# A change to a kernel

A Trainium2 kernel in Tile. Each change is traced through the code before it is run; then its result is given, and at the end why.

## The inputs

From the reference program:

~~~python
kernel_name = 'mk_adj_resnorm_d4_adj_256_8a2271'
~~~

The reference program's inputs, by name, type and shape:

~~~text
x: float32 [128, 64, 256]
adj: float32 [128, 64, 64]
nodemask: float32 [128, 64]
L0_gnn_W1: float32 [5, 256, 512]
L0_gnn_b1: float32 [5, 512]
L0_gnn_W2: float32 [5, 512, 256]
L0_gnn_b2: float32 [5, 256]
L0_gnn_fusion_w: float32 [5]
L1_gnn_W: float32 [256, 256]
L1_gnn_b: float32 [256]
L2_gnn_W: float32 [256, 256]
L2_gnn_conv_w: float32 [4]
L2_gnn_conv_b: float32 [1]
L3_gnn_weight: float32 [5, 256, 256]
L3_gnn_w_ih: float32 [768, 256]
L3_gnn_w_hh: float32 [768, 256]
L3_gnn_b_ih: float32 [768]
L3_gnn_b_hh: float32 [768]
~~~

## The kernel

This version passes the check below.

~~~python
from contextlib import ExitStack
import numpy as np
import concourse.bass as bass
import concourse.tile as tile
from concourse import mybir
from concourse._compat import with_exitstack
F32 = mybir.dt.float32
AF = mybir.ActivationFunctionType
ALU = mybir.AluOpType
AX = mybir.AxisListType
PSUM = bass.MemoryType.PSUM
B, N, D, HID, L = 128, 64, 256, 512, 5
NG, NJ = 5, 25
GROUPS = [
    list(range(25)),
    [0, 1, 2, 3, 4, 5, 6, 7, 8],
    [0, 9, 10, 11, 12, 13, 14],
    [6, 7, 8, 12, 13, 14],
    [3, 4, 5, 9, 10, 11],
]
CB = 8
H = CB * N // 2
NCH = B // CB
NP = CB // 2
SB = 16
NS = B // SB
RUNS = [[(0, 25)], [(0, 9)], [(0, 1), (9, 6)], [(6, 3), (12, 3)], [(3, 3), (9, 3)]]
TILES = [(0, 4 * i, 4) for i in range(4)] + [(1, 8 * i, 8) for i in range(2)] + [(g, 0, SB) for g in (2, 3, 4)]
NT = len(TILES)
TROWS = [n * len(GROUPS[g]) for g, _, n in TILES]
TR = max(TROWS)
TOFF = [sum(TROWS[:t]) for t in range(NT)]
NC0 = sum(TROWS)
EPS_LN = 1e-5
@with_exitstack
def gnn_stack(
    ctx: ExitStack,
    tc: tile.TileContext,
    x: bass.AP,
    adj: bass.AP,
    maskT: bass.AP,
    w1: bass.AP,
    b1T: bass.AP,
    w2: bass.AP,
    b2: bass.AP,
    fusion_w: bass.AP,
    l1w: bass.AP,
    l1b: bass.AP,
    l2wT: bass.AP,
    conv_w: bass.AP,
    conv_b: bass.AP,
    wlT: bass.AP,
    wihT: bass.AP,
    whhT: bass.AP,
    bihT: bass.AP,
    bhhT: bass.AP,
    c_ident: bass.AP,
    c_pair: bass.AP,
    c_block0: bass.AP,
    c_eye0: bass.AP,
    out: bass.AP,
):
    nc = tc.nc
    wp = ctx.enter_context(tc.tile_pool(name="wp", bufs=1))
    small = ctx.enter_context(tc.tile_pool(name="small", bufs=4))
    dram = ctx.enter_context(tc.tile_pool(name="dram", bufs=1, space=bass.MemoryType.DRAM))
    def const(src, shape, name, eng=None, pool=wp):
        t = pool.tile(shape, F32, name=name)
        (eng or nc.sync).dma_start(t, src)
        return t
    def spread(src, n, name, pool=wp):
        return const(bass.AP(tensor=src.tensor, offset=src.offset, ap=[[0, 128], [1, n]]), [128, n], name, pool=pool)
    def inv_sqrt(v, n, p, name):
        z = small.tile([p, n], F32, name=name + "z")
        nc.vector.tensor_scalar(z, v, 0.0, None, op0=ALU.is_equal)
        s = small.tile([p, n], F32, name=name + "s")
        nc.vector.tensor_add(s, v, z)
        r = small.tile([p, n], F32, name=name + "r")
        nc.gpsimd.tensor_tensor(r, s, mhalf[:p, :n], ALU.pow)
        o = small.tile([p, n], F32, name=name + "o")
        nc.vector.scalar_tensor_tensor(o, v, 0.0, r, op0=ALU.not_equal, op1=ALU.mult)
        return o
    def layernorm(y):
        st = small.tile([128, NP, 6], F32, name="st")
        mv = small.tile([128, NP, 2], F32, name="mv")
        for p in range(NP):
            nc.vector.bn_stats(st[:, p, :], y[:, p, :])
            nc.vector.bn_aggr(mv[:, p, :], st[:, p, :])
        ve = small.tile([128, NP], F32, name="ve")
        nc.vector.tensor_scalar(ve, mv[:, :, 1], EPS_LN, None, op0=ALU.add)
        rs = small.tile([128, NP], F32, name="rs")
        nc.gpsimd.tensor_tensor(rs, ve, mhalf[:, :NP], ALU.pow)
        for p in range(NP):
            nc.vector.tensor_scalar(
                y[:, p, :], y[:, p, :], mv[:, p, 0:1], rs[:, p : p + 1], op0=ALU.subtract, op1=ALU.mult
            )
    def interleave(*gens):
        gens = list(gens)
        while gens:
            for g in list(gens):
                try:
                    next(g)
                except StopIteration:
                    gens.remove(g)
    xv = x.rearrange("(c p two) n d -> c (two n) p d", p=NP, two=2)
    av = adj.rearrange("(c p two) n m -> c (two n) p m", p=NP, two=2)
    ov = out.rearrange("(c p two) n d -> c (two n) p d", p=NP, two=2)
    mhalf = wp.tile([128, NT], F32, name="mhalf")
    nc.vector.memset(mhalf, -0.5)
    x1 = [dram.tile([128, NP, D], F32, name=f"x1_{c}") for c in range(NCH)]
    with ExitStack() as c0:
        w0 = c0.enter_context(tc.tile_pool(name="w0", bufs=1))
        work = c0.enter_context(tc.tile_pool(name="work0", bufs=1))
        pt = c0.enter_context(tc.tile_pool(name="pt0", bufs=8, space=PSUM))
        def psum(name):
            return pt.tile([128, 512], F32, tag="pt", name=name)
        a0 = [w0.tile([TR, NT, NJ], F32, name=f"a0_{i}") for i in range(2)]
        for t in a0:
            nc.vector.memset(t, 0.0)
        A0 = w0.tile([TR, NT, TR], F32, name="A0")
        nc.gpsimd.memset(A0, 0.0)
        def load0(s):
            xg = work.tile([TR, NT, D], F32, name="xg", bufs=2)
            for t, (g, b0, nb) in enumerate(TILES):
                b = slice(s * SB + b0, s * SB + b0 + nb)
                row = 0
                for f, n in RUNS[g]:
                    rows = slice(row, row + nb * n)
                    row += nb * n
                    col = 0
                    for fc, m in RUNS[g]:
                        nc.sync.dma_start(a0[s % 2][rows, t, col : col + m], adj[b, f : f + n, fc : fc + m])
                        col += m
                    nc.sync.dma_start(xg[rows, t, :], x[b, f : f + n, :])
            xt = []
            for c in (2 * s, 2 * s + 1):
                t = work.tile([128, NP, D], F32, name="xt0", bufs=4)
                nc.sync.dma_start(t, xv[c])
                xt.append(t)
            return a0[s % 2], xg, xt
        loaded = {0: load0(0)}
        ident = const(c_ident, [128, 128], "ident", nc.scalar)
        eye0 = const(c_eye0, [TR, NT, NJ], "eye0", nc.scalar, w0)
        block0 = const(c_block0, [TR, 4, TR], "block0", nc.scalar, w0)
        b1 = const(b1T, [128, NG * 4], "b1", nc.scalar, w0)
        W1 = w0.tile([128, NG, 2, HID], F32, name="W1")
        W2 = w0.tile([128, NG, 4, D], F32, name="W2")
        for g in range(NG):
            nc.scalar.dma_start(W1[:, g], w1[g].rearrange("(k p) e -> p k e", p=128))
            nc.gpsimd.dma_start(W2[:, g], w2[g].rearrange("(k p) e -> p k e", p=128))
        b2c = const(b2.rearrange("g (k p) -> p (g k)", p=128), [128, NG * 2], "b2", pool=w0)
        fw = spread(fusion_w, NG, "fw", w0)
        fm = small.tile([128, 1], F32, name="fm")
        nc.vector.tensor_reduce(fm, fw, AX.X, ALU.max, negate=True)
        fe = small.tile([128, NG], F32, name="fe")
        nc.scalar.activation(fe, fw, AF.Exp, bias=fm)
        fs = small.tile([128, 1], F32, name="fs")
        nc.vector.reduce_sum(fs, fe, axis=AX.X)
        fr = small.tile([128, 1], F32, name="fr")
        nc.vector.reciprocal(fr, fs)
        gw = w0.tile([128, NG], F32, name="gw")
        nc.vector.tensor_scalar(gw, fe, fr, None, op0=ALU.mult)
        gb2 = w0.tile([128, NG, 2], F32, name="gb2")
        nc.vector.tensor_mul(gb2, b2c.rearrange("p (g k) -> p g k", k=2), gw[:, :, None].to_broadcast([128, NG, 2]))
        F = w0.tile([128, 2, SB, N], F32, name="fusedT")
        nc.gpsimd.memset(F, 0.0)
        ready = {}
        def prep(s):
            a, xg, xt = loaded.pop(s)
            ae = work.tile([TR, NT, NJ], F32, name="ae", bufs=1)
            nc.vector.tensor_add(ae, a, eye0)
            deg = small.tile([TR, NT], F32, name="deg")
            nc.vector.tensor_reduce(deg, ae, AX.X, ALU.add)
            dinv = inv_sqrt(deg, NT, TR, "d0")
            nc.vector.tensor_mul(ae, ae, dinv[:, :, None].to_broadcast([TR, NT, NJ]))
            yield
            for ts, r, nb, n, m in ((slice(0, 4), 100, 4, 25, 0), (slice(4, 6), 72, 8, 9, 1)):
                w = ts.stop - ts.start
                nc.vector.tensor_mul(
                    A0[:r, ts, :r].rearrange("p t (b n) -> p t b n", n=n),
                    ae[:r, ts, None, :n].to_broadcast([r, w, nb, n]),
                    block0[:r, None, m, :r].rearrange("p t (b n) -> p t b n", n=n).to_broadcast([r, w, nb, n]),
                )
            for t in range(6, NT):
                r, m, o, c = TROWS[t], 2 if t == 6 else 3, 0, 0
                for _, n in RUNS[TILES[t][0]]:
                    nc.vector.tensor_mul(
                        A0[:r, t, o : o + SB * n].rearrange("p (b n) -> p b n", n=n),
                        ae[:r, t, None, c : c + n].to_broadcast([r, SB, n]),
                        block0[:r, m, o : o + SB * n].rearrange("p (b n) -> p b n", n=n),
                    )
                    o, c = o + SB * n, c + n
            yield
            AT = work.tile([TR, NT, TR], F32, name="AT0", bufs=2)
            for t0 in range(0, NT, 4):
                n = min(4, NT - t0)
                p = psum("pT")[:TR, : n * TR].rearrange("p (t n) -> p t n", t=n)
                for t in range(n):
                    nc.tensor.transpose(p[:, t, :], A0[:, t0 + t, :], ident[:TR, :TR])
                nc.vector.tensor_mul(
                    AT[:, t0 : t0 + n, :], p, dinv[:, t0 : t0 + n, None].to_broadcast([TR, n, TR])
                )
            yield
            ag0 = work.tile([128, 2, NC0], F32, name="ag0", bufs=2)
            half = TOFF[4]
            for ts, o, w in ((range(4), 0, half), (range(4, NT), half, NC0 - half)):
                for k in range(2):
                    p = psum("pa0")
                    for t in ts:
                        r = TROWS[t]
                        nc.tensor.matmul(
                            p[:, TOFF[t] - o : TOFF[t] - o + r], xg[:r, t, k * 128 : (k + 1) * 128], AT[:r, t, :r],
                            start=True, stop=True,
                        )
                    nc.scalar.copy(ag0[:, k, o : o + w], p[:, :w])
                yield
            ready[s] = AT, ag0, xt
        def groups(s):
            AT, ag0, xt = ready.pop(s)
            hgs, s2s = {}, {}
            def at(g):
                ts = [t for t in range(NT) if TILES[t][0] == g]
                return ts, TOFF[ts[0]], sum(TROWS[t] for t in ts)
            def hidden(g):
                _, o, w = at(g)
                hg = work.tile([128, 4, w], F32, name="hg0" if g == 0 else "hg", bufs=1 if g == 0 else 2)
                for e in range(4):
                    p = psum("ph")[:, :w]
                    for k in range(2):
                        nc.tensor.matmul(
                            p, W1[:, g, k, e * 128 : (e + 1) * 128], ag0[:, k, o : o + w], start=k == 0, stop=k == 1
                        )
                    nc.scalar.activation(hg[:, e, :], p, AF.Relu, bias=b1[:, g * 4 + e : g * 4 + e + 1])
                hgs[g] = hg
            def support(g):
                ts, o, w = at(g)
                hg, s2 = hgs.pop(g), []
                for u in range(0, len(ts), 2):
                    tu = ts[u : u + 2]
                    p = psum("ps").rearrange("p (t d) -> p t d", t=2)
                    r = TROWS[tu[0]]
                    for h, t in enumerate(tu):
                        for e in range(4):
                            nc.tensor.matmul(
                                p[:r, h, :], hg[:, e, TOFF[t] - o : TOFF[t] - o + r], W2[:, g, e, :],
                                start=e == 0, stop=e == 3,
                            )
                    sv = work.tile([TR, 2, D], F32, name="s2", bufs=3)
                    nc.scalar.copy(sv[:r, : len(tu), :], p[:r, : len(tu), :])
                    s2 += [sv[:r, h, :] for h in range(len(tu))]
                s2s[g] = s2
            def add(g):
                ts, o, w = at(g)
                s2 = s2s.pop(g)
                z = None if g == 0 else work.tile([128, 2, 144], F32, name="z0", bufs=2)
                for k in range(2):
                    p = psum("po")[:, :w]
                    for u, t in enumerate(ts):
                        r = TROWS[t]
                        nc.tensor.matmul(
                            p[:, TOFF[t] - o : TOFF[t] - o + r], s2[u][:, k * 128 : (k + 1) * 128], AT[:r, t, :r],
                            start=True, stop=True,
                        )
                    nc.scalar.activation(
                        F[:, k, :, 0:NJ] if g == 0 else z[:, k, :w],
                        p.rearrange("p (b n) -> p b n", n=NJ) if g == 0 else p,
                        AF.Relu, bias=gb2[:, g, k : k + 1], scale=gw[:, g : g + 1],
                    )
                if g:
                    o = 0
                    for f, n in RUNS[g]:
                        v = F[:, :, :, f : f + n]
                        nc.vector.tensor_add(v, v, z[:, :, o : o + SB * n].rearrange("p k (b n) -> p k b n", n=n))
                        o += SB * n
            for i in range(NG + 2):
                for f, g in ((hidden, i), (support, i - 1), (add, i - 2)):
                    if 0 <= g < NG:
                        f(g)
                        yield
            ready[s, "x"] = xt
        def residual(s):
            for c, xt in zip((2 * s, 2 * s + 1), ready.pop((s, "x"))):
                for t in range(NP // 2):
                    p = psum("pse").rearrange("p (q d) -> p q d", q=2)
                    for h in range(2):
                        b = (c % 2) * CB + 4 * t + 2 * h
                        for k in range(2):
                            nc.tensor.transpose(
                                p[:, h, k * 128 : (k + 1) * 128], F[:, k, b : b + 2, :].rearrange("p b n -> p (b n)"),
                                ident,
                            )
                    nc.vector.tensor_add(xt[:, 2 * t : 2 * t + 2, :], p, xt[:, 2 * t : 2 * t + 2, :])
                yield
                layernorm(xt)
                nc.sync.dma_start(x1[c], xt)
                yield
        for _ in prep(0):
            pass
        for s in range(NS):
            beside = []
            if s:
                beside.append(residual(s - 1))
            if s + 1 < NS:
                loaded[s + 1] = load0(s + 1)
                beside.append(prep(s + 1))
            interleave(*beside, groups(s))
        interleave(residual(NS - 1))
    work = ctx.enter_context(tc.tile_pool(name="work", bufs=1))
    pg = ctx.enter_context(tc.tile_pool(name="pg", bufs=5, space=PSUM))
    pt = ctx.enter_context(tc.tile_pool(name="pt", bufs=3, space=PSUM))
    def psum(name):
        return pt.tile([128, 512], F32, tag="pt", name=name)
    def load(c):
        a64 = work.tile([128, NP, N], F32, name="a64", bufs=2)
        nc.sync.dma_start(a64, av[c])
        xt = work.tile([128, NP, D], F32, name="xt", bufs=5)
        nc.sync.dma_start(xt, x1[c])
        return a64, xt
    loaded = {0: load(0), 1: load(1)}
    pair = const(c_pair, [128, 2, N], "pair", nc.scalar)
    cw = spread(conv_w, 4, "cw")
    cb = spread(conv_b, 1, "cb")
    l1bs = spread(l1b, D, "l1bs")
    L1W = const(l1w.rearrange("(k p) e -> p k e", p=128), [128, 2, D], "L1W")
    L2W = const(l2wT.rearrange("(k p) e -> p k e", p=128), [128, 2, D], "L2W")
    bih = const(bihT, [128, 6], "bih")
    bhh = const(bhhT, [128, 6], "bhh")
    mask = const(maskT, [128, B // 2], "mask")
    brz = wp.tile([128, 4], F32, name="brz")
    nc.vector.tensor_add(brz, bih[:, 0:4], bhh[:, 0:4])
    cI = wp.tile([128, 3, 128], F32, name="cI")
    for k in range(3):
        nc.vector.tensor_scalar(cI[:, k, :], ident, cw[:, k : k + 1], None, op0=ALU.mult)
    V = [wp.tile([128, 3, 7, 128], F32, name=f"V{l}") for l in range(L)]
    WHH = wp.tile([128, 3, 7, 128], F32, name="WHH")
    def factors(w, w21):
        nc.vector.tensor_add(w[:, 4, :], w21, w[:, 3, :])
        nc.gpsimd.tensor_sub(w[:, 6, :], w[:, 0, :], w21)
        nc.vector.tensor_sub(w[:, 5, :], w[:, 4, :], w[:, 0, :])
        nc.vector.tensor_sub(w[:, 2, :], w[:, 1, :], w[:, 5, :])
    def fold():
        st = work.tile([128, 4, 2, D], F32, tag="RZ", name="ih", bufs=2)
        whh = work.tile([128, 2, 3 * D], F32, tag="NI", name="whh", bufs=2)
        for q in range(3):
            nc.gpsimd.dma_start(st[:, q], wihT[:, q * D : (q + 1) * D].rearrange("(k p) e -> p k e", p=128))
        nc.gpsimd.dma_start(whh, whhT.rearrange("(k p) e -> p k e", p=128))
        wl = work.tile([128, 4, 2, D], F32, tag="RZ", name="wl", bufs=2)
        wls = [wl[:, l] for l in range(4)] + [st[:, 3]]
        for l in range(L):
            nc.gpsimd.dma_start(wls[l], wlT[l].rearrange("(k p) e -> p k e", p=128))
        yield
        for q in range(3):
            o = q * D
            nc.scalar.copy(WHH[:, q, 0:2, :], whh[:, :, o : o + 128])
            nc.scalar.copy(WHH[:, q, 3, :], whh[:, 1, o + 128 : o + D])
            factors(WHH[:, q], whh[:, 0, o + 128 : o + D])
            yield
        for l in range(L):
            for q in range(3):
                p = psum("pf").rearrange("p (j e) -> p j e", j=2)
                for j in range(2):
                    for k in range(2):
                        nc.tensor.matmul(
                            p[:, j, :], wls[l][:, k, j * 128 : (j + 1) * 128], st[:, q, k, :], start=k == 0, stop=k == 1
                        )
                w = V[l][:, q]
                nc.scalar.copy(w[:, 0:2, :], p[:, :, 0:128])
                nc.scalar.copy(w[:, 3, :], p[:, 1, 128:256])
                w21 = work.tile([128, 128], F32, name="w21", bufs=2)
                nc.scalar.copy(w21, p[:, 0, 128:256])
                factors(w, w21)
                yield
    def sums(a, name):
        t = work.tile([128, 4, H], F32, tag="T" + name, name="T" + name, bufs=2)
        nc.gpsimd.tensor_sub(t[:, 0, :], a[:, 0, H:], a[:, 0, :H])
        nc.gpsimd.tensor_sub(t[:, 1, :], a[:, 1, H:], t[:, 0, :])
        nc.gpsimd.tensor_sub(t[:, 3, :], a[:, 1, :H], t[:, 1, :])
        nc.gpsimd.tensor_sub(t[:, 2, :], a[:, 1, H:], a[:, 0, H:])
        return t
    def products(bank, i, sides):
        first = i in (1, 5, 6, 7)
        n = len(sides[0])
        for g, side in enumerate(sides):
            for m, (w, q, a, t) in enumerate(side):
                rhs = {1: a[:, 0, :H], 2: a[:, 1, :H], 3: a[:, 1, H:], 4: t[:, 3, :], 5: t[:, 0, :], 6: t[:, 1, :], 7: t[:, 2, :]}[i]
                nc.tensor.matmul(
                    bank[:, g, :], w[:, q, i - 1, :], rhs, start=first and g == 0 and m == 0, stop=m == n - 1,
                    skip_group_check=True,
                )
    def two_gates(C, sides, name):
        a, b, c, d = (
            pg.tile([128, 2, H], F32, tag="pg", name=f"p{s}{name}") for s in "abcd"
        )
        u2 = work.tile([128, 2, H], F32, name="u2", bufs=2)
        u3 = work.tile([128, 2, H], F32, name="u3", bufs=2)
        products(a, 1, sides)
        products(b, 6, sides)
        nc.scalar.copy(u2, a)
        nc.vector.tensor_add(u2, b, u2)
        products(c, 7, sides)
        nc.vector.tensor_add(u3, c, u2)
        products(d, 5, sides)
        nc.vector.tensor_add(C[:, :, 1, H:], d, u3)
        products(a, 2, sides)
        products(c, 4, sides)
        nc.vector.tensor_add(C[:, :, 1, :H], c, u2)
        products(d, 3, sides)
        nc.vector.tensor_add(C[:, :, 0, H:], d, u2)
        return a
    def gather(src, m, name, tag="ag"):
        a = work.tile([128, 2, NP * 128], F32, tag=tag, name=name, bufs=2 if tag == "agg" else 1)
        for k in range(2):
            p = psum("pa")
            for q in range(NP):
                nc.tensor.matmul(
                    p[:, q * 128 : (q + 1) * 128], src[:, q, k * 128 : (k + 1) * 128], m[:, q, :], start=True, stop=True
                )
            nc.scalar.copy(a[:, k, :], p)
        return a
    state = {}
    def mid(c):
        a64, xt = loaded.pop(c)
        Ab = work.tile([128, NP, 128], F32, name="Ab", bufs=1)
        nc.vector.tensor_mul(
            Ab.rearrange("p q (b m) -> p q b m", b=2),
            a64[:, :, None, :].to_broadcast([128, NP, 2, N]),
            pair[:, None, :, :].to_broadcast([128, NP, 2, N]),
        )
        A01 = work.tile([128, NP, 128], F32, name="A01", bufs=4)
        nc.vector.tensor_scalar(A01, Ab, 0.0, None, op0=ALU.not_equal)
        rsum = small.tile([128, NP], F32, name="rsum")
        nc.vector.tensor_reduce(rsum, a64, AX.X, ALU.add)
        rdeg = small.tile([128, NP], F32, name="rdeg")
        nc.vector.tensor_scalar(rdeg, rsum, 1.0, None, op0=ALU.add)
        rinv = small.tile([128, NP], F32, name="rinv")
        nc.vector.tensor_scalar(rinv, rsum, 1e-9, None, op0=ALU.add)
        nc.vector.reciprocal(rinv, rinv)
        dinv1 = inv_sqrt(rdeg, NP, 128, "d1")
        A1 = work.tile([128, NP, 128], F32, name="A1", bufs=1)
        nc.vector.tensor_add(A1, Ab, ident[:, None, :].to_broadcast([128, NP, 128]))
        nc.vector.tensor_mul(A1, A1, dinv1[:, :, None].to_broadcast([128, NP, 128]))
        nc.vector.tensor_mul(Ab, Ab, rinv[:, :, None].to_broadcast([128, NP, 128]))
        yield
        AT1 = work.tile([128, NP, 128], F32, name="AT1", bufs=1)
        p = psum("pT1").rearrange("p (q n) -> p q n", q=NP)
        for q in range(NP):
            nc.tensor.transpose(p[:, q, :], A1[:, q, :], ident)
        nc.vector.tensor_mul(AT1, p, dinv1[:, :, None].to_broadcast([128, NP, 128]))
        poly = work.tile([128, NP, 128], F32, tag="poly", name="poly3", bufs=2)
        p = psum("pT2").rearrange("p (q n) -> p q n", q=NP)
        for q in range(NP):
            nc.tensor.transpose(p[:, q, :], Ab[:, q, :], ident)
        nc.vector.scalar_tensor_tensor(
            poly, p, cw[:, 3:4], cI[:, 2, None, :].to_broadcast([128, NP, 128]), op0=ALU.mult, op1=ALU.add
        )
        yield
        ag = gather(xt, AT1, "ag1")
        for k in (1, 0):
            p = psum("pp").rearrange("p (q n) -> p q n", q=NP)
            for q in range(NP):
                nc.tensor.matmul(p[:, q, :], Ab[:, q, :], poly[:, q, :], start=True, stop=True)
            poly = work.tile([128, NP, 128], F32, tag="poly", name=f"poly{k}", bufs=2)
            nc.vector.tensor_add(poly, p, cI[:, k, None, :].to_broadcast([128, NP, 128]))
        yield
        for u in range(NP // 2):
            p = psum("pd").rearrange("p (q d) -> p q d", q=2)
            for h in range(2):
                q = 2 * u + h
                for k in range(2):
                    nc.tensor.matmul(
                        p[:, h, :], ag[:, k, q * 128 : (q + 1) * 128], L1W[:, k, :], start=k == 0, stop=k == 1
                    )
            nc.vector.tensor_add(xt[:, 2 * u : 2 * u + 2, :], p, xt[:, 2 * u : 2 * u + 2, :])
        nc.vector.tensor_add(xt, xt, l1bs[:, None, :].to_broadcast([128, NP, D]))
        layernorm(xt)
        yield
        ag = gather(xt, poly, "ag2")
        yield
        for u in range(NP // 2):
            p = psum("pd").rearrange("p (q d) -> p q d", q=2)
            for h in range(2):
                q = 2 * u + h
                for k in range(2):
                    nc.tensor.matmul(
                        p[:, h, :], ag[:, k, q * 128 : (q + 1) * 128], L2W[:, k, :], start=k == 0, stop=k == 1
                    )
            v = work.tile([128, 2, D], F32, name="v", bufs=1)
            nc.scalar.activation(v, p, AF.Identity, bias=cb)
            nc.vector.scalar_tensor_tensor(v, v, 0.2, v, op0=ALU.mult, op1=ALU.max)
            nc.vector.tensor_add(xt[:, 2 * u : 2 * u + 2, :], v, xt[:, 2 * u : 2 * u + 2, :])
        layernorm(xt)
        state[c] = (xt, A01)
        yield
    def back(c):
        xt, A01 = state.pop(c)
        hT = work.tile([128, 2, NP * 128], F32, tag="hT", name="hT", bufs=4)
        for k in range(2):
            p = psum("pT3")
            for q in range(NP):
                nc.tensor.transpose(p[:, q * 128 : (q + 1) * 128], xt[:, q, k * 128 : (k + 1) * 128], ident)
            nc.scalar.copy(hT[:, k, :], p)
        agg = gather(xt, A01, "agg", "agg")
        th, ta = sums(hT, "h"), sums(agg, "a")
        yield
        for l in range(L):
            hn = work.tile([128, 2, NP * 128], F32, tag="hT", name="hn", bufs=4)
            RZ = work.tile([128, 2, 2, NP * 128], F32, tag="RZ", name="RZ", bufs=2)
            p = two_gates(RZ, [[(WHH, q, hT, th), (V[l], q, agg, ta)] for q in (0, 1)], "rz")
            for q in range(2):
                nc.scalar.activation(RZ[:, q, 0, :H], p[:, q, :], AF.Sigmoid, bias=brz[:, 2 * q : 2 * q + 1])
            for q in range(2):
                nc.scalar.activation(RZ[:, q, 1, :], RZ[:, q, 1, :], AF.Sigmoid, bias=brz[:, 2 * q + 1 : 2 * q + 2])
                nc.scalar.activation(RZ[:, q, 0, H:], RZ[:, q, 0, H:], AF.Sigmoid, bias=brz[:, 2 * q : 2 * q + 1])
            yield
            NI = work.tile([128, 2, 2, NP * 128], F32, tag="NI", name="NI", bufs=2)
            p = two_gates(NI, [[(V[l], 2, agg, ta)], [(WHH, 2, hT, th)]], "n")
            n, d = NI[:, 1], RZ[:, 0]
            for j, f, i, h in (
                (0, slice(0, H), p[:, 0, :], p[:, 1, :]),
                (1, slice(0, 2 * H), NI[:, 0, 1, :], n[:, 1, :]),
                (0, slice(H, 2 * H), NI[:, 0, 0, H:], n[:, 0, H:]),
            ):
                nc.vector.scalar_tensor_tensor(
                    n[:, j, f], h, bhh[:, 4 + j : 5 + j], RZ[:, 0, j, f], op0=ALU.add, op1=ALU.mult
                )
                nc.vector.tensor_add(n[:, j, f], i, n[:, j, f])
            for j in (1, 0):
                nc.scalar.activation(n[:, j, :], n[:, j, :], AF.Tanh, bias=bih[:, 4 + j : 5 + j])
                nc.gpsimd.tensor_sub(d[:, j, :], hT[:, j, :], n[:, j, :])
                nc.vector.tensor_mul(d[:, j, :], d[:, j, :], RZ[:, 1, j, :])
                nc.vector.tensor_add(hn[:, j, :], d[:, j, :], n[:, j, :])
            hT = hn
            if l < L - 1:
                th = sums(hT, "h")
                h = work.tile([128, NP, D], F32, name="h", bufs=1)
            for k in range(2):
                p = psum("pT4")
                for q in range(NP):
                    nc.tensor.transpose(p[:, q * 128 : (q + 1) * 128], hT[:, k, q * 128 : (q + 1) * 128], ident)
                pv = p.rearrange("p (q f) -> p q f", q=NP)
                f = slice(k * 128, (k + 1) * 128)
                if l < L - 1:
                    nc.scalar.copy(h[:, :, f], pv)
                else:
                    for q in range(NP):
                        nc.vector.scalar_tensor_tensor(
                            xt[:, q, f], pv[:, q, :], mask[:, c * NP + q : c * NP + q + 1], xt[:, q, f],
                            op0=ALU.mult, op1=ALU.add,
                        )
            if l < L - 1:
                agg = gather(h, A01, "agg", "agg")
                ta = sums(agg, "a")
            yield
        layernorm(xt)
        nc.sync.dma_start(ov[c], xt)
    def both(*gens):
        for g in gens:
            yield from g
    interleave(both(mid(0), mid(1)), fold())
    for u in range(0, NCH, 2):
        nxt = []
        for c in (u + 2, u + 3):
            if c < NCH:
                loaded[c] = load(c)
                nxt.append(mid(c))
        a, b = back(u), back(u + 1)
        next(a)
        next(a)
        interleave(b, a, both(*nxt))
def _constants():
    ident = np.eye(128, dtype=np.float32)
    b128 = np.arange(128) // N
    pair = np.repeat((b128[:, None] == np.arange(2)[None]).astype(np.float32), N, axis=1).reshape(128, 2, N)
    block = np.zeros((TR, 4, TR), np.float32)
    eye = np.zeros((TR, NT, NJ), np.float32)
    for t, (g, _, nb) in enumerate(TILES):
        graph = np.concatenate([np.repeat(np.arange(nb), n) for _, n in RUNS[g]])
        local = np.concatenate(
            [sum(m for _, m in RUNS[g][:i]) + np.tile(np.arange(n), nb) for i, (_, n) in enumerate(RUNS[g])]
        )
        r = TROWS[t]
        block[:r, min(g, 3), :r] = graph[:, None] == graph[None]
        eye[np.arange(r), t, local] = 1.0
    return {"ident": ident, "pair": pair, "block0": block, "eye0": eye}
def kernel(**inputs):
    import concourse.bacc as _bacc
    from concourse.bass_utils import run_bass_kernel_spmd as _run
    def columns(v, n):
        return np.asarray(v).reshape(n, 128).T
    given = {
        "x": inputs["x"],
        "adj": inputs["adj"],
        "maskT": columns(inputs["nodemask"], B // 2),
        "w1": inputs["L0_gnn_W1"],
        "b1T": columns(inputs["L0_gnn_b1"], NG * 4),
        "w2": inputs["L0_gnn_W2"],
        "b2": inputs["L0_gnn_b2"],
        "fusion_w": inputs["L0_gnn_fusion_w"],
        "l1w": inputs["L1_gnn_W"],
        "l1b": inputs["L1_gnn_b"],
        "l2wT": np.asarray(inputs["L2_gnn_W"]).T,
        "conv_w": inputs["L2_gnn_conv_w"],
        "conv_b": inputs["L2_gnn_conv_b"],
        "wlT": np.asarray(inputs["L3_gnn_weight"]).transpose(0, 2, 1),
        "wihT": np.asarray(inputs["L3_gnn_w_ih"]).T,
        "whhT": np.asarray(inputs["L3_gnn_w_hh"]).T,
        "bihT": columns(inputs["L3_gnn_b_ih"], 6),
        "bhhT": columns(inputs["L3_gnn_b_hh"], 6),
    }
    given.update({f"c_{k}": v for k, v in _constants().items()})
    nc = _bacc.Bacc("TRN2", target_bir_lowering=False, num_devices=1)
    arrays, args = {}, {}
    for name, v in given.items():
        a = np.ascontiguousarray(v)
        arrays[f"in_{name}_dram"] = a
        args[name] = nc.dram_tensor(f"in_{name}_dram", a.shape, mybir.dt.from_np(a.dtype), kind="ExternalInput").ap()
    args["out"] = nc.dram_tensor("out_0_dram", (B, N, D), F32, kind="ExternalOutput").ap()
    with tile.TileContext(nc) as tc:
        gnn_stack(tc, **args)
    r = _run(nc, [arrays], core_ids=[0])
    return r.results[0]["out_0_dram"]
~~~

## The check

Each version is built for the chip and then run in the instruction-level simulator with its race detector on. The run must end, and the outputs must be finite and agree with the reference within bounds. A version can fail by a data race, a semaphore race, a deadlock, NaN or inf, wrong values, a read of memory that it has not written, or a refusal by the build. The simulator fills memory that was never written with NaN and refuses most reads of bytes that still belong to an earlier tile. Tile gives a tile its slot at its first write; tiles of one tag take their slots in the order in which the code first writes them, while other ready work may be reordered; a deadlock over slots is found when the kernel is built. The race detector takes semaphore waits and drains, with what follows from them, as order. Queue order serves between TensorE's matmuls and transposes, except in the row-tile case below; on another engine it does not order a compute instruction's write after an earlier compute instruction's read, whatever the distance. It also counts as data races, when nothing orders them, two engines on one PSUM bank and 32-partition quadrant, reads included; two matmuls from different row tiles of one tiling mode into one bank and quadrant; and two Pool instructions in which different Q7 cores both read or both write the same 16 partitions, the cores being counted from each operand's start partition. A wait on an engine's compute instruction covers its earlier compute instructions. Most reads of SBUF or PSUM bytes last written under another tensor's name are refused, padding included.

## Change 1, to the kernel above

~~~diff
--- before.py
+++ after.py
@@ -80,7 +80,7 @@
         o = small.tile([p, n], F32, name=name + "o")
         nc.vector.scalar_tensor_tensor(o, v, 0.0, r, op0=ALU.not_equal, op1=ALU.mult)
         return o
-    def layernorm(y):
+    def layernorm(y, act=False):
         st = small.tile([128, NP, 6], F32, name="st")
         mv = small.tile([128, NP, 2], F32, name="mv")
         for p in range(NP):
@@ -90,10 +90,18 @@
         nc.vector.tensor_scalar(ve, mv[:, :, 1], EPS_LN, None, op0=ALU.add)
         rs = small.tile([128, NP], F32, name="rs")
         nc.gpsimd.tensor_tensor(rs, ve, mhalf[:, :NP], ALU.pow)
+        if act:
+            nb = small.tile([128, NP], F32, name="nb")
+            nc.vector.scalar_tensor_tensor(nb, mv[:, :, 0], -1.0, rs, op0=ALU.mult, op1=ALU.mult)
         for p in range(NP):
-            nc.vector.tensor_scalar(
-                y[:, p, :], y[:, p, :], mv[:, p, 0:1], rs[:, p : p + 1], op0=ALU.subtract, op1=ALU.mult
-            )
+            if act:
+                nc.scalar.activation(
+                    y[:, p, :], y[:, p, :], AF.Identity, bias=nb[:, p : p + 1], scale=rs[:, p : p + 1]
+                )
+            else:
+                nc.vector.tensor_scalar(
+                    y[:, p, :], y[:, p, :], mv[:, p, 0:1], rs[:, p : p + 1], op0=ALU.subtract, op1=ALU.mult
+                )
     def interleave(*gens):
         gens = list(gens)
         while gens:
@@ -372,41 +380,48 @@
                 yield
     def sums(a, name):
         t = work.tile([128, 4, H], F32, tag="T" + name, name="T" + name, bufs=2)
-        nc.gpsimd.tensor_sub(t[:, 0, :], a[:, 0, H:], a[:, 0, :H])
-        nc.gpsimd.tensor_sub(t[:, 1, :], a[:, 1, H:], t[:, 0, :])
-        nc.gpsimd.tensor_sub(t[:, 3, :], a[:, 1, :H], t[:, 1, :])
-        nc.gpsimd.tensor_sub(t[:, 2, :], a[:, 1, H:], a[:, 0, H:])
+        nc.gpsimd.tensor_sub(t[:, 0:2, :], a[:, :, H:], a[:, 0, :].rearrange("p (s n) -> p s n", s=2))
+        nc.gpsimd.tensor_sub(t[:, 2, :], a[:, 1, H:], t[:, 0, :])
+        nc.gpsimd.tensor_sub(t[:, 3, :], a[:, 1, :H], t[:, 2, :])
         return t
-    def products(bank, i, sides):
-        first = i in (1, 5, 6, 7)
-        n = len(sides[0])
-        for g, side in enumerate(sides):
-            for m, (w, q, a, t) in enumerate(side):
-                rhs = {1: a[:, 0, :H], 2: a[:, 1, :H], 3: a[:, 1, H:], 4: t[:, 3, :], 5: t[:, 0, :], 6: t[:, 1, :], 7: t[:, 2, :]}[i]
-                nc.tensor.matmul(
-                    bank[:, g, :], w[:, q, i - 1, :], rhs, start=first and g == 0 and m == 0, stop=m == n - 1,
-                    skip_group_check=True,
-                )
-    def two_gates(C, sides, name):
-        a, b, c, d = (
-            pg.tile([128, 2, H], F32, tag="pg", name=f"p{s}{name}") for s in "abcd"
-        )
-        u2 = work.tile([128, 2, H], F32, name="u2", bufs=2)
-        u3 = work.tile([128, 2, H], F32, name="u3", bufs=2)
-        products(a, 1, sides)
-        products(b, 6, sides)
-        nc.scalar.copy(u2, a)
-        nc.vector.tensor_add(u2, b, u2)
-        products(c, 7, sides)
-        nc.vector.tensor_add(u3, c, u2)
-        products(d, 5, sides)
-        nc.vector.tensor_add(C[:, :, 1, H:], d, u3)
-        products(a, 2, sides)
-        products(c, 4, sides)
-        nc.vector.tensor_add(C[:, :, 1, :H], c, u2)
-        products(d, 3, sides)
-        nc.vector.tensor_add(C[:, :, 0, H:], d, u2)
-        return a
+    class Gates:
+        def __init__(self, C, sides, name):
+            self.C, self.sides, self.name = C, sides, name
+            self.copies = {}
+        def multiply(self, bank, i):
+            for g, side in enumerate(self.sides):
+                for m, (w, q, a, t) in enumerate(side):
+                    rhs = {
+                        1: a[:, 0, :H], 2: a[:, 1, :H], 3: a[:, 1, H:], 4: t[:, 3, :], 5: t[:, 0, :], 6: t[:, 2, :],
+                        7: t[:, 1, :],
+                    }[i]
+                    nc.tensor.matmul(
+                        bank[:, g, :], w[:, q, i - 1, :], rhs, start=i in (1, 2, 5) and g == 0 and m == 0,
+                        stop=m == len(side) - 1, skip_group_check=True,
+                    )
+        def bank(self, s):
+            return pg.tile([128, 2, H], F32, tag="pg", name=f"p{s}{self.name}")
+        def product(self, i):
+            C = self.C
+            if i == 1:
+                self.a = self.bank("a")
+            if i in (1, 6, 7, 4):
+                self.multiply(self.a, i)
+                if i != 4:
+                    c = self.copies[i] = work.tile([128, 2, H], F32, tag="copy", name=f"c{i}", bufs=4)
+                    nc.scalar.copy(c, self.a)
+                if i == 7:
+                    nc.vector.tensor_add(C[:, :, 1, H:], self.d, self.copies.pop(7))
+            elif i == 2:
+                b = self.bank("b")
+                self.multiply(b, i)
+                nc.vector.tensor_add(C[:, :, 0, :H], b, self.copies.pop(1))
+            else:
+                if i == 5:
+                    self.d = self.bank("d")
+                self.multiply(self.d, i)
+                if i == 3:
+                    nc.vector.tensor_add(C[:, :, 0, H:], self.d, self.copies.pop(6))
     def gather(src, m, name, tag="ag"):
         a = work.tile([128, 2, NP * 128], F32, tag=tag, name=name, bufs=2 if tag == "agg" else 1)
         for k in range(2):
@@ -472,7 +487,7 @@
                     )
             nc.vector.tensor_add(xt[:, 2 * u : 2 * u + 2, :], p, xt[:, 2 * u : 2 * u + 2, :])
         nc.vector.tensor_add(xt, xt, l1bs[:, None, :].to_broadcast([128, NP, D]))
-        layernorm(xt)
+        layernorm(xt, act=True)
         yield
         ag = gather(xt, poly, "ag2")
         yield
@@ -488,85 +503,138 @@
             nc.scalar.activation(v, p, AF.Identity, bias=cb)
             nc.vector.scalar_tensor_tensor(v, v, 0.2, v, op0=ALU.mult, op1=ALU.max)
             nc.vector.tensor_add(xt[:, 2 * u : 2 * u + 2, :], v, xt[:, 2 * u : 2 * u + 2, :])
-        layernorm(xt)
+        layernorm(xt, act=True)
         state[c] = (xt, A01)
         yield
-    def back(c):
-        xt, A01 = state.pop(c)
-        hT = work.tile([128, 2, NP * 128], F32, tag="hT", name="hT", bufs=4)
-        for k in range(2):
-            p = psum("pT3")
+    class Chunk:
+        def __init__(self, c):
+            self.c, self.l = c, 0
+            self.xt, self.A01 = state.pop(c)
+        def transpose(self, src, k, name):
+            p = psum(name)
             for q in range(NP):
-                nc.tensor.transpose(p[:, q * 128 : (q + 1) * 128], xt[:, q, k * 128 : (k + 1) * 128], ident)
-            nc.scalar.copy(hT[:, k, :], p)
-        agg = gather(xt, A01, "agg", "agg")
-        th, ta = sums(hT, "h"), sums(agg, "a")
-        yield
-        for l in range(L):
-            hn = work.tile([128, 2, NP * 128], F32, tag="hT", name="hn", bufs=4)
-            RZ = work.tile([128, 2, 2, NP * 128], F32, tag="RZ", name="RZ", bufs=2)
-            p = two_gates(RZ, [[(WHH, q, hT, th), (V[l], q, agg, ta)] for q in (0, 1)], "rz")
+                nc.tensor.transpose(p[:, q * 128 : (q + 1) * 128], src(q, k), ident)
+            return p
+        def state_of_layer2(self):
+            self.hT = work.tile([128, 2, NP * 128], F32, tag="hT", name="hT", bufs=4)
+            for k in range(2):
+                p = self.transpose(lambda q, k: self.xt[:, q, k * 128 : (k + 1) * 128], k, "pT3")
+                nc.scalar.copy(self.hT[:, k, :], p)
+            self.th = sums(self.hT, "h")
+        def messages(self, h=None):
+            self.agg = gather(self.xt if h is None else h, self.A01, "agg", "agg")
+            self.ta = sums(self.agg, "a")
+        def rz(self, i):
+            if i == 1:
+                self.RZ = work.tile([128, 2, 2, NP * 128], F32, tag="RZ", name="RZ", bufs=2)
+                self.g = Gates(
+                    self.RZ, [[(WHH, q, self.hT, self.th), (V[self.l], q, self.agg, self.ta)] for q in (0, 1)], "rz"
+                )
+            self.g.product(i)
+            RZ = self.RZ
             for q in range(2):
-                nc.scalar.activation(RZ[:, q, 0, :H], p[:, q, :], AF.Sigmoid, bias=brz[:, 2 * q : 2 * q + 1])
-            for q in range(2):
-                nc.scalar.activation(RZ[:, q, 1, :], RZ[:, q, 1, :], AF.Sigmoid, bias=brz[:, 2 * q + 1 : 2 * q + 2])
-                nc.scalar.activation(RZ[:, q, 0, H:], RZ[:, q, 0, H:], AF.Sigmoid, bias=brz[:, 2 * q : 2 * q + 1])
-            yield
-            NI = work.tile([128, 2, 2, NP * 128], F32, tag="NI", name="NI", bufs=2)
-            p = two_gates(NI, [[(V[l], 2, agg, ta)], [(WHH, 2, hT, th)]], "n")
-            n, d = NI[:, 1], RZ[:, 0]
-            for j, f, i, h in (
-                (0, slice(0, H), p[:, 0, :], p[:, 1, :]),
-                (1, slice(0, 2 * H), NI[:, 0, 1, :], n[:, 1, :]),
-                (0, slice(H, 2 * H), NI[:, 0, 0, H:], n[:, 0, H:]),
-            ):
-                nc.vector.scalar_tensor_tensor(
-                    n[:, j, f], h, bhh[:, 4 + j : 5 + j], RZ[:, 0, j, f], op0=ALU.add, op1=ALU.mult
+                b = brz[:, 2 * q : 2 * q + 1], brz[:, 2 * q + 1 : 2 * q + 2]
+                if i == 7:
+                    nc.scalar.activation(RZ[:, q, 1, H:], RZ[:, q, 1, H:], AF.Sigmoid, bias=b[1])
+                elif i == 4:
+                    nc.scalar.activation(RZ[:, q, 1, :H], self.g.a[:, q, :], AF.Sigmoid, bias=b[1])
+                elif i == 3:
+                    nc.scalar.activation(RZ[:, q, 0, :], RZ[:, q, 0, :], AF.Sigmoid, bias=b[0])
+        def n(self, i):
+            if i == 1:
+                self.NI = work.tile([128, 2, 2, NP * 128], F32, tag="NI", name="NI", bufs=2)
+                self.gn = Gates(
+                    self.NI, [[(V[self.l], 2, self.agg, self.ta)], [(WHH, 2, self.hT, self.th)]], "n"
                 )
-                nc.vector.tensor_add(n[:, j, f], i, n[:, j, f])
-            for j in (1, 0):
-                nc.scalar.activation(n[:, j, :], n[:, j, :], AF.Tanh, bias=bih[:, 4 + j : 5 + j])
-                nc.gpsimd.tensor_sub(d[:, j, :], hT[:, j, :], n[:, j, :])
-                nc.vector.tensor_mul(d[:, j, :], d[:, j, :], RZ[:, 1, j, :])
-                nc.vector.tensor_add(hn[:, j, :], d[:, j, :], n[:, j, :])
-            hT = hn
-            if l < L - 1:
-                th = sums(hT, "h")
-                h = work.tile([128, NP, D], F32, name="h", bufs=1)
-            for k in range(2):
-                p = psum("pT4")
-                for q in range(NP):
-                    nc.tensor.transpose(p[:, q * 128 : (q + 1) * 128], hT[:, k, q * 128 : (q + 1) * 128], ident)
+            self.gn.product(i)
+            I, n, r = self.NI[:, 0], self.NI[:, 1], self.RZ[:, 0]
+            if i == 7:
+                self.reset(1, slice(H, 2 * H), I[:, 1, H:], n[:, 1, H:])
+            elif i == 4:
+                self.reset(1, slice(0, H), self.gn.a[:, 0, :], self.gn.a[:, 1, :])
+                self.hn = work.tile([128, 2, NP * 128], F32, tag="hT", name="hn", bufs=4)
+                self.update(1)
+            elif i == 3:
+                self.reset(0, slice(0, 2 * H), I[:, 0, :], n[:, 0, :])
+                self.update(0)
+        def reset(self, j, f, i, h):
+            n, r = self.NI[:, 1], self.RZ[:, 0]
+            nc.vector.scalar_tensor_tensor(n[:, j, f], h, bhh[:, 4 + j : 5 + j], r[:, j, f], op0=ALU.add, op1=ALU.mult)
+            nc.vector.tensor_add(n[:, j, f], i, n[:, j, f])
+        def update(self, j):
+            n, d, z = self.NI[:, 1, j, :], self.RZ[:, 0, j, :], self.RZ[:, 1, j, :]
+            nc.scalar.activation(n, n, AF.Tanh, bias=bih[:, 4 + j : 5 + j])
+            nc.vector.tensor_sub(d, self.hT[:, j, :], n)
+            nc.vector.tensor_mul(d, d, z)
+            nc.vector.tensor_add(self.hn[:, j, :], d, n)
+        def turn(self):
+            self.hT = self.hn
+            last = self.l == L - 1
+            if not last:
+                self.th = sums(self.hT, "h")
+                self.h = work.tile([128, NP, D], F32, name="h", bufs=1)
+            for k in (1, 0):
+                p = self.transpose(lambda q, k: self.hT[:, k, q * 128 : (q + 1) * 128], k, "pT4")
                 pv = p.rearrange("p (q f) -> p q f", q=NP)
                 f = slice(k * 128, (k + 1) * 128)
-                if l < L - 1:
-                    nc.scalar.copy(h[:, :, f], pv)
-                else:
-                    for q in range(NP):
-                        nc.vector.scalar_tensor_tensor(
-                            xt[:, q, f], pv[:, q, :], mask[:, c * NP + q : c * NP + q + 1], xt[:, q, f],
-                            op0=ALU.mult, op1=ALU.add,
-                        )
-            if l < L - 1:
-                agg = gather(h, A01, "agg", "agg")
-                ta = sums(agg, "a")
-            yield
-        layernorm(xt)
-        nc.sync.dma_start(ov[c], xt)
+                if not last:
+                    nc.scalar.copy(self.h[:, :, f], pv)
+                    continue
+                for q in range(NP):
+                    nc.vector.scalar_tensor_tensor(
+                        self.xt[:, q, f], pv[:, q, :], mask[:, self.c * NP + q : self.c * NP + q + 1], self.xt[:, q, f],
+                        op0=ALU.mult, op1=ALU.add,
+                    )
+        def close(self):
+            if self.l < L - 1:
+                self.messages(self.h)
+            else:
+                layernorm(self.xt, act=True)
+                nc.sync.dma_start(ov[self.c], self.xt)
+            self.l += 1
     def both(*gens):
         for g in gens:
             yield from g
-    interleave(both(mid(0), mid(1)), fold())
-    for u in range(0, NCH, 2):
-        nxt = []
-        for c in (u + 2, u + 3):
-            if c < NCH:
-                loaded[c] = load(c)
-                nxt.append(mid(c))
-        a, b = back(u), back(u + 1)
-        next(a)
-        next(a)
-        interleave(b, a, both(*nxt))
+    def begin(c, box):
+        k = Chunk(c)
+        k.state_of_layer2()
+        yield
+        k.messages()
+        box.append(k)
+        yield
+    with tc.manual_schedule(engines={mybir.EngineType.PE}):
+        interleave(both(mid(0), mid(1)), fold())
+        ready = []
+        for c in (0, 1):
+            for _ in begin(c, ready):
+                pass
+        before = None
+        for u in range(0, NCH, 2):
+            two = [ready.pop(0), ready.pop(0)]
+            filler = iter(())
+            if u + 2 < NCH:
+                for c in (u + 2, u + 3):
+                    loaded[c] = load(c)
+                filler = both(mid(u + 2), mid(u + 3), begin(u + 2, ready), begin(u + 3, ready))
+            for t in range(2 * L):
+                x, w = two[t % 2], before
+                slots = [
+                    lambda: x.rz(1), w and (lambda: w.n(4)), lambda: x.rz(2), w and (lambda: w.n(3)), lambda: x.rz(6),
+                    None, lambda: x.rz(5), lambda: x.rz(7), lambda: x.n(1), w and w.turn, lambda: x.rz(4),
+                    lambda: x.n(2), None, lambda: x.rz(3), w and w.close, lambda: x.n(6), lambda: x.n(5), None, lambda: x.n(7),
+                ]
+                for f in slots:
+                    if f:
+                        f()
+                    else:
+                        next(filler, None)
+                before = x
+            for _ in filler:
+                pass
+        before.n(4)
+        before.n(3)
+        before.turn()
+        before.close()
 def _constants():
     ident = np.eye(128, dtype=np.float32)
     b128 = np.arange(128) // N
~~~

### Trace

1. Hunks in order.
 - `layernorm` gains `act`, with a new `nb` tile in `small` and a ScalarE normalise.
 - `sums` makes three Pool subtractions instead of four, and rows 1 and 2 of `t` swap meaning.
 - `products`/`two_gates` become `Gates`, with banks a, b, d on tag `pg` (bufs 5) and copies on tag `copy` (bufs 4).
 - `mid` calls `layernorm(xt, act=True)` twice.
 - `back` becomes `Chunk` plus `begin`. Tags `hT`, `Th`, `Ta`, `agg`, `RZ` and `NI` are now used in another order.
 - The driver runs inside `tc.manual_schedule(engines={PE})` with a slot list and a filler.

2. Does the affine match? `nb` is -mean·rs, and the activation gives rs·y + nb, which equals (y - mean)·rs. ScalarE computes `func(scale*in+bias)` and takes [128,1] pointers for both operands. `nb` is written by VectorE just before, under its own name. Closed.

3. Do the new `sums` agree with `multiply`? H = 256, so `a[:, 0, :]` splits into [128,2,256], the shape of `a[:, :, H:]`. With blocks x11, x12, x21, x22: row 0 is x12-x11, row 1 is x22-x12, row 2 is x22-row 0, row 3 is x21-row 2. Formerly rows 1 and 2 were the other way round, and the map swaps too: `6: t[:, 2, :]`, `7: t[:, 1, :]`. The values agree.

4. Do the accumulations agree? Bank a holds P1, then P1+P6, then +P7, then +P4, copied out after the first three. C[0,:H] is P2 + c1. C[1,H:] is P5 + c7. C[0,H:] is P5+P3+c6. The quarter left in `a` is P1+P6+P7+P4. Each is the old formula.

 [128,2,256] fp32 is 2 KiB, one bank. `start` falls only on the first matmul of products 1, 2 and 5. The Trainium skill's PSUM page says it clears the whole bank's bits, so side g=1 overwrites first and later products add. Product 5 precedes 7 in the slot list, so `self.d` exists at 7.

5. Does `pg` run out? At `rz(1)` the other chunk's a and d are live, making three; `rz(2)` adds b, which is freed at once. Old d goes at `n(3)`, before `rz(5)`. Later a_rz, d_rz, a_n and b_n make four, and a_rz goes at `rz(4)`. Five slots suffice. For `copy`, the peak is c6, c7 and the n gate's c1, under four.

6. Now the filler. `mid` has six yields and `begin` has two, so `both(mid, mid, begin, begin)` gives sixteen stops: #13 writes the first new chunk's hT and Th, #14 its agg and Ta, #15 the second's hT and Th, #16 its agg and Ta.

 Call the running chunks A, B and the next two C, D. With u=0, t=0, `before` is None, so the four `w` slots are falsy and also call `next(filler, None)`; with three literal None entries that is seven stops. t=1 reaches #10, t=2 reaches #13, t=3 reaches #16.

7. Does tag `hT` (bufs 4) hold? After #15, hT of A, B, C and D are all live, and at t=4 `w.n(4)` of B asks for `hn`. The first write of hn_B is the last add of `update(1)`. The remaining readers of hT_B, the `n(3)` matmuls and the subtraction in `update(0)`, do not depend on hn_B. VectorE work that is ready may move ahead, so hT_B can be released and its slot used. This tag alone does not close a cycle.

8. Does tag `agg` hold? `gather` still says `bufs=2 if tag == "agg" else 1`. Before the change only a and b of the current pair called it for `agg`; the next pair began after they ended. Now by code order:
 - Before t=0: agg_A0 and agg_B0, both slots.
 - t=1, `w.close` of A: agg_A1 takes agg_A0's slot, freed by A's `n(3)` at the start of t=1.
 - t=2, close of B: agg_B1 takes agg_B0's slot.
 - t=3, slot 3: A's `n(3)` is the last reader of agg_A1.
 - t=3, slot 5, stop #14: `k.messages()` writes agg_C into that slot. Occupants: agg_C and agg_B1.
 - t=3, slot 14: `w.close` of A calls `self.messages(self.h)`, and agg_A2 needs a slot. agg_B1 is read until B's `n(3)`, at t=4 slot 3.
 - t=3, slot 17, stop #16: agg_D follows agg_A2 in the tag's order.

9. Who can free a slot for agg_A2? agg_C waits for chunk C's gates, in the next u. agg_B1 waits for B's `n(3)`. At t=4, slot 0 is `x.rz(1)` of A, whose V matmuls read agg_A2. If PE keeps code order, as `manual_schedule` over PE suggests, `rz(1)` stands before B's `n(3)`: agg_A2 waits for `n(3)`, and `n(3)` waits behind `rz(1)`. That is a cycle.

10. Would a freer PE order break it? Suppose B's `n(3)` moves ahead and agg_A2 takes that slot. Next is agg_D, taking A2's slot once A's layer-2 gates finish. C and D then hold both slots. agg_B2 was due at t=4's close, and B's layer-2 gates need it. C's gates need RZ tiles, first written after those of A and B on the tag `RZ`, so C cannot run first. B waits for C or D to release agg, and C waits for B. The cycle stands without the PE order.

11. Other tags: `Ta` and `Th` have `bufs=2` too, and C and D hold theirs from stops #13 to #16 until the next u, so they have the same shortage. `xt` (5) holds at most five chunks and `A01` (4) four, and both fit.

12. Weighing: arithmetic, banks, operands and flags come out right. The early `begin` of two chunks keeps four aggregates wanted on two slots, so no order of release serves them. Slots are assigned at the build, so the forecast is a deadlock found there, before any simulated value or race matters.

Verdict before the run: it deadlocks (chance of passing: 4 in 100).

### Result

The version deadlocked.

~~~text
DeadlockException: Deadlock detected!
Tile xt_5128 (needed by I-5129, InstDMACopy from kernel.py::325) is waiting for a slot of tag 'xt' (without tag= or offset=, a tile's tag is its name) of pool 'work' (bufs=5); all of that tag's slots are held by xt_2940, xt_2944, xt_3569, xt_3573, xt_5124.
Tile Ab_5567 (needed by I-5568, InstTensorTensor from kernel.py::439) is waiting for a slot of tag 'Ab' (without tag= or offset=, a tile's tag is its name) of pool 'work' (bufs=1); all of that tag's slots are held by Ab_5168.
Tile A01_5170 (needed by I-5171, InstTensorScalarPtr from kernel.py::445) is waiting for a slot of tag 'A01' (without tag= or offset=, a tile's tag is its name) of pool 'work' (bufs=4); all of that tag's slots are held by A01_2980, A01_3184, A01_3585, A01_3789.
Tile a64_6738 (needed by I-6739, InstDMACopy from kernel.py::323) is waiting for a slot of tag 'a64' (without tag= or offset=, a tile's tag is its name) of pool 'work' (bufs=2); all of that tag's slots are held by a64_5126, a64_6734.
Tile Th_4280 (needed by I-4281, InstTensorTensor from kernel.py::383) is waiting for a slot of tag 'Th' (without tag= or offset=, a tile's tag is its name) of pool 'work' (bufs=2); all of that tag's slots are held by Th_4085, Th_4194.
Tile agg_4331 (needed by I-4337, InstTensorCopy from kernel.py::433) is waiting for a slot of tag 'agg' (without tag= or offset=, a tile's tag is its name) of pool 'work' (bufs=2); all of that tag's slots are held by agg_4157, agg_4243.
Tile pa_4362 (needed by I-4363, InstMatmult from kernel.py::430) is waiting for a slot of tag 'pt' of pool 'pt' (bufs=3); all of that tag's slots are held by pa_4332, pa_4338, pa_4356.
If the tiles on a line above must be live at the same time, raise bufs= for their tag or give some of them another tag.
  line 686, in kernel: with tile.TileContext(nc) as tc:
~~~

## Trying a fix

Steps 8, 9 and 11 found it: agg_4331 and Th_4280 (A's third layer) wait on 4157/4243 and 4085/4194, held by B and early C. PE stands at D's gather, pa_4362, before B's `n(3)`. Each `begin` must follow the retiring chunk's `n(3)`.

~~~diff
--- before.py
+++ after.py
@@ -606,16 +606,19 @@
         interleave(both(mid(0), mid(1)), fold())
         ready = []
-        for c in (0, 1):
-            for _ in begin(c, ready):
-                pass
+        for _ in begin(0, ready):
+            pass
         before = None
         for u in range(0, NCH, 2):
-            two = [ready.pop(0), ready.pop(0)]
-            filler = iter(())
+            two = []
+            filler = begin(u + 1, ready)
             if u + 2 < NCH:
                 for c in (u + 2, u + 3):
                     loaded[c] = load(c)
-                filler = both(mid(u + 2), mid(u + 3), begin(u + 2, ready), begin(u + 3, ready))
+                filler = both(filler, mid(u + 2), mid(u + 3))
             for t in range(2 * L):
+                if t < 2:
+                    two.append(ready.pop(0))
+                if t == 2 * L - 1 and u + 2 < NCH:
+                    filler = begin(u + 2, ready)
                 x, w = two[t % 2], before
                 slots = [
~~~

C begins at t=9 after A's last `n(3)`, and D at the next t=0 after B's, so `agg`, `Ta` and `Th` hold two live tiles each. `hT` stays within four, `xt` peaks at five, and no space is added. D is complete by slot 12, before t=1 pops it; the mids end well before t=9. What remains is a race or build refusal that the deadlock hid in the new gates or the PE schedule. Chance of passing: 85 in 100.

The patched version passed the check.

The run confirms that the patched order builds without the deadlock and passes; it was not run on a chip. It cures the fault, since each `begin` after those of the first pair now starts after a retiring chunk's last `n(3)`. The freedom to begin both next chunks early is given up; their start still falls among the running chunks' products. "Steps 8, 9 and 11 found it" is too wide: step 9's cycle lies at `rz(1)`, which TensorE never reached.

## Why change 1 failed

The rule comes from the terms of the check: tiles of one tag are first written in code order, so when all `bufs` slots of a tag are held, the first write of the next tile must wait, and the uses that free a slot must not in turn depend on that write or stand behind what waits for it. The driver's order of calls decides this. In the kernel before the change, `back` of the next pair began after the current pair had ended, so `agg`, `Th` and `Ta` served two chunks at a time.

On a chip. The build stops while the instructions are being ordered, so no program exists and nothing reaches a chip.

The trace in hindsight. Step 8 decided it, and its occupants of `agg`, C's tile beside B's, fit the message.

Step 9 named a real cycle at `rz(1)` of t=4, but TensorE stops earlier, in D's gather at t=3: the three `pt` banks were left out of the trace. Step 9 also leaned on a guess about what `manual_schedule` does; the message fits that guess. Step 10's freer order was not run.

Step 11 is false in "C and D hold theirs": by the order of the code the two `Th` slots are held by B and C, and D's was never written. It rightly saw `Th` short, and the patched version lacks that shortage.

The failing run alone leaves the value steps, 2 to 4, unsettled, but the patched version keeps the lines they treat and passes.

To carry over. When a software pipeline starts the next work items before the current ones finish, count the live tiles per tag in code order, ask where the count exceeds `bufs` whether a slot can be freed without the waiting tile, and include the PSUM banks that hold results waiting to be copied into those tiles ahead of the instructions that would free them.
